# A change to a kernel

A Trainium2 kernel in raw Bass. Each change is traced through the code before it is run; then its result is given, and at the end why.

## The inputs

From the reference program:

~~~python
kernel_name = 'mk_flamingo_gated_d2_seqx_r4_fb84e5'
~~~

The reference program's inputs, by name, type and shape:

~~~text
x: float32 [16, 100, 512]
ctx_512: float32 [16, 361, 128]
g_xattn: float32 [2]
g_ffn: float32 [2]
L0_xattn_Wq: float32 [2048, 512]
L0_xattn_w_kc_q: float32 [16, 128, 384]
L0_xattn_w_kc_kv: float32 [16, 128, 128]
L0_xattn_W_qr: float32 [16, 384, 64]
L0_xattn_W_kr: float32 [16, 128, 64]
L0_xattn_Wo: float32 [512, 2048]
L0_ffn_w_gate: float32 [2048, 512]
L0_ffn_w_up: float32 [2048, 512]
L0_ffn_w_down: float32 [512, 2048]
L1_xattn_Wq: float32 [512, 512]
L1_xattn_Wkv_expand: float32 [1024, 128]
L1_xattn_Wout: float32 [512, 512]
L1_ffn_Wr: float32 [512, 7]
L1_ffn_br: float32 [7]
L1_ffn_gate_bias: float32 [7]
L1_ffn_Wup: float32 [7, 512, 512]
L1_ffn_bup: float32 [7, 512]
L1_ffn_Wgate: float32 [7, 512, 512]
L1_ffn_bgate: float32 [7, 512]
L1_ffn_Wdown: float32 [7, 512, 512]
L1_ffn_bdown: float32 [7, 512]
L1_ffn_Wsu: float32 [512, 512]
L1_ffn_bsu: float32 [512]
L1_ffn_Wsg: float32 [512, 512]
L1_ffn_bsg: float32 [512]
L1_ffn_Wsd: float32 [512, 512]
L1_ffn_bsd: float32 [512]
~~~

## The kernel

This version passes the check below. Parts that the changes do not touch are left out, as marked.

~~~python
from contextlib import ExitStack
import concourse.bass as bass
from concourse import mybir
from concourse.alu_op_type import AluOpType as ALU
F32 = mybir.dt.float32
F32R = mybir.dt.float32r
BF16 = mybir.dt.bfloat16
ACT = mybir.ActivationFunctionType
AX = mybir.AxisListType
B, S, D = 16, 100, 512
L, DC = 361, 128
LE = L + L % 2
KC = D // 128
EPS = 1e-5
H0, DK, CQ, R = 16, 128, 384, 64
PAIRS = H0 // 2
CB = CQ // 128
LC, LCN = 121, 3
HB = B // 2
HT = HB * S
NT = 400
GB = NT // S
W_Q, W_KC, W_R = 0, KC * 256, KC * 256 + 2 * CQ
W_KR = W_R + 2 * CB * 2 * R
W_KV = W_KR + DC
W_O = W_KV + 2 * DC
# ... lines 27 to 31 left out
        self.ident = self.sbuf("identity", [128, 128])
# ... lines 33 to 40 left out
        self.ps = ctx.enter_context(nc.psum_tensor("banks", [128, 8, 512], F32))
    def sbuf(self, name, shape, dt=F32, ctx=None):
        return (ctx or self.ctx).enter_context(self.nc.sbuf_tensor(name, shape, dt))
    def sem(self, name):
        s = self.nc.alloc_semaphore(name)
        self.stage_sems.append(s)
        return s
# ... lines 48 to 57 left out
def norm_stats_dve(dve, core, s, tiles):
# ... lines 59 to 68 left out
    steps = [
# ... lines 70 to 74 left out
        lambda: dve.scalar_tensor_tensor(out=m, in0=core.mv[:, lo:hi, 0], scalar=-1.0, in1=y,
                                         op0=ALU.mult, op1=ALU.mult),
    ]
    for k, step in enumerate(steps):
# ... lines 79 to 84 left out
def latent_attention(core, half, x_in, ctx_in, g_x, g_f, w_pack, rope_q, rope_k, first):
    nc, ps = core.nc, core.ps
# ... lines 87 to 89 left out
    with ExitStack() as own:
        def sb(name, shape, dt=F32):
            return core.sbuf(tag + name, shape, dt, own)
        def sem(name):
            return core.sem(tag + name)
        xth = sb("xn_t_high", [128, KC, HT], F32R)
        xtl = sb("xn_t_low", [128, KC, HT], F32R)
        kvh = sb("kv_t_high", [DC, HB, LE], F32R)
        kvl = sb("kv_t_low", [DC, HB, LE], F32R)
        kv = sb("kv_rows", [LC, HB, LCN, DC])
# ... lines 100 to 102 left out
        mh, ml = sb("wout_high", [DC, 2, D], F32R), sb("wout_low", [DC, 2, D], F32R)
        qh, ql = sb("q_high", [DK, 2, NT], F32R), sb("q_low", [DK, 2, NT], F32R)
        roped = sb("q_roped", [128, 2, 2, CB, NT])
        rank = sb("q_rank", [2 * R, NT])
        kh, kl = sb("qk_high", [DC, 2, HT], F32R), sb("qk_low", [DC, 2, HT], F32R)
        ch, cl = sb("ctx_high", [DC, 2, 2, S], F32R), sb("ctx_low", [DC, 2, 2, S], F32R)
        prob = sb("probs", [S, 4, LC * LCN])
        probt = sb("probs_t", [LC, 2, LCN, 2, S])
# ... lines 111 to 113 left out
        flat = roped[:, :, :, :, :].rearrange("p a b c n -> p (a b c n)")
        raw = flat[0:LC, 0:HB * LCN * DC].rearrange("p (b c d) -> p b c d", b=HB, c=LCN)
        trigk = wts[1][0:LC, 0:2 * LCN * DC].rearrange("p (t c d) -> p t c d", t=2, c=LCN)
        turned = wts[1][0:LC, 2 * LCN * DC:4 * LCN * DC].rearrange("p (i c d) -> p i c d", i=2, c=LCN)
        xn = [wts[1][0:S, 4 * LCN * DC + i * D:4 * LCN * DC + (i + 1) * D] for i in range(2)]
        ns = NormSems(core, tag)
# ... lines 120 to 126 stand in the diff
        w_high, w_split = sem("weights_high"), sem("weights_split")
        w0 = wts[0]
        parts0 = ((w0[:, W_Q:W_KC], wqh[:].rearrange("p k c -> p (k c)"), wql[:].rearrange("p k c -> p (k c)")),
                  (w0[:, W_KC:W_R], wch[:], wcl[:]))
        with nc.Block() as block:
            @block.sync
            def _(sp):
                if first:
                    sp.dma_start(core.x[:], x_in.rearrange("b s d -> s b d")).then_inc(x_loaded, 16)
                sp.wait_ge(pads_zero, 1)
                for c in range(LCN):
                    n = min(LC, L - c * LC)
                    sp.dma_start(raw[0:n, :, c, :],
                                 ctx_in[b0:b0 + HB, c * LC:c * LC + n, :].rearrange("b p d -> p b d")
                                 ).then_inc(kv_loaded, 16)
                sp.dma_start(w0[:], w_pack[0]).then_inc(w_in[0], 16)
            @block.scalar
            def _(act):
                act.dma_start(trigk, rope_k).then_inc(tabs, 16)
                act.dma_start(trig[:], rope_q).then_inc(tabs, 16)
                if first:
                    act.dma_start(core.gates[:, 0:2], g_x.rearrange("(a n) -> a n", a=1)
                                  .to_broadcast([128, 2])).then_inc(tabs, 16)
                    act.dma_start(core.gates[:, 2:4], g_f.rearrange("(a n) -> a n", a=1)
                                  .to_broadcast([128, 2])).then_inc(tabs, 16)
                    act.wait_ge(tabs, 64)
# ... lines 153 to 155 left out
                for i in range(HB):
                    act.wait_ge(x_t, i + 1)
                    act.copy(xth[:, :, i * S:(i + 1) * S],
                             ps[:, i % 2, 0:KC * S].rearrange("p (k s) -> p k s", k=KC)).then_inc(x_high, 1)
                    act.wait_ge(kv_t, i + 1)
                    act.copy(kvh[:, i, 0:L], ps[:, 2 + i % 2, 0:L]).then_inc(kv_high, 1)
                    if i == HB - 3:
                        act.wait_ge(w_in[0], 16)
                        for w, high, _low in parts0:
                            act.copy(high, w).then_inc(w_high, 1)
            @block.gpsimd
            def _(pool):
                pool.memset(raw[:, :, LCN - 1, :], 0.0).then_inc(pads_zero, 1)
                pool.memset(prob[:, :, L:LC * LCN], 0.0)
                pool.memset(kvh[:, :, L:LE].bitcast(F32), 0.0)
                pool.memset(kvl[:, :, L:LE].bitcast(F32), 0.0)
                if first:
                    pool.memset(core.zero[:], 0.0)
                    pool.memset(core.eps[:], EPS).then_inc(const_ready, 1)
                    pool.memset(core.ident[:], 0.0).then_inc(ident_zero, 1)
                    pool.wait_ge(ident_zero, 1)
                    pool.affine_select(out=core.ident[:], in_=core.ident[:], compare_op=ALU.not_equal,
                                       fill=1.0, base=0, pattern=[[-1, 128]],
                                       channel_multiplier=1).then_inc(ident_zero, 1)
                pool.wait_ge(tabs, 32 if not first else 64)
                pool.wait_ge(kv_loaded, 16 * LCN)
# ... lines 182 to 193 stand in the diff
                dve.tensor_tensor(xtl[:, :, i * S:(i + 1) * S],
                                  ps[:, i % 2, 0:KC * S].rearrange("p (k s) -> p k s", k=KC),
                                  xth[:, :, i * S:(i + 1) * S].bitcast(F32), ALU.subtract).then_inc(x_low, 1)
                dve.wait_ge(kv_high, i + 1)
                dve.tensor_tensor(kvl[:, i, 0:L], ps[:, 2 + i % 2, 0:L], kvh[:, i, 0:L].bitcast(F32),
                                  ALU.subtract).then_inc(kv_low, 1)
            @block.vector
            def _(dve):
# ... lines 202 to 208 stand in the diff
                                      core.nmr[:, t:t + 1], ALU.mult, ALU.add).then_inc(normed, 1)
                    if i >= 1:
                        low_parts(dve, i - 1)
                for k, (w, high, low) in enumerate(parts0):
                    dve.wait_ge(w_high, k + 1)
                    dve.tensor_tensor(low, w, high.bitcast(F32), ALU.subtract).then_inc(w_split, 1)
                low_parts(dve, HB - 1)
            @block.tensor
            def _(pe):
                if first:
                    pe.wait_ge(ident_zero, 2)
                for i in range(HB):
                    pe.wait_ge(normed, i + 1)
                    if i >= 2:
                        pe.wait_ge(x_low, i - 1)
                    for k in range(KC):
                        mm = pe.transpose(ps[:, i % 2, k * S:(k + 1) * S], xn[i % 2][:, k * 128:(k + 1) * 128],
                                          core.ident[0:S, 0:S])
                    mm.then_inc(x_t, 1)
                    pe.wait_ge(kv_roped, i + 1)
                    if i >= 2:
                        pe.wait_ge(kv_low, i - 1)
                    for c in range(LCN):
                        n = min(LC, L - c * LC)
                        mm = pe.transpose(ps[:, 2 + i % 2, c * LC:c * LC + n], kv[0:n, i, c, :],
                                          core.ident[0:n, 0:n])
# ... lines 235 to 244 left out
        o_psum, o_add = sem("out_psum"), sem("out_added")
        UNITS = 2 * (HT // NT)
# ... lines 247 to 257 left out
        def wview(par):
            w = wts[par]
            return dict(
# ... lines 261 to 263 left out
                kv=w[:, W_KV:W_O].rearrange("p (h d) -> p h d", h=2),
                o=w[:, W_O:W_ALL].rearrange("p (h d) -> p h d", h=2))
        with nc.Block() as block:
            @block.sync
            def _(sp):
                sp.dma_start(wts[1][:], w_pack[1]).then_inc(w_in[1], 16)
                with sp.Fori(1, PAIRS // 2) as i:
                    for par in range(2):
                        n = i * 2 + par
                        sp.wait_ge(k_psum, (n - 1) * UNITS)
                        sp.dma_start(wts[par][:], w_pack[n]).then_inc(w_in[par], 16)
            @block.gpsimd
            def _(pool):
                def split(n, i, par):
                    w = wview(par)
                    pool.wait_ge(w_in[par], (i + 1) * 16)
                    pool.wait_ge(a_psum, n * UNITS)
                    pool.tensor_tensor(wqh[:].rearrange("p k c -> p (k c)"), w["q"],
                                       core.zero[:, 0:1].to_broadcast([128, KC * 256]), ALU.add).then_inc(w_high, 1)
                    pool.wait_ge(w_high, n * 2 + 1)
                    pool.tensor_tensor(wql[:].rearrange("p k c -> p (k c)"), w["q"],
                                       wqh[:].rearrange("p k c -> p (k c)").bitcast(F32),
                                       ALU.subtract).then_inc(w_split, 1)
                    pool.wait_ge(b_psum, n * UNITS * CB)
                    pool.tensor_tensor(wch[:], w["kc"], core.zero[:, 0:1].to_broadcast([128, 2 * CQ]),
                                       ALU.add).then_inc(w_high, 1)
                    pool.wait_ge(w_high, n * 2 + 2)
                    pool.tensor_tensor(wcl[:], w["kc"], wch[:].bitcast(F32),
                                       ALU.subtract).then_inc(w_split, 1)
# ... lines 293 to 297 left out
            def _(pe):
# ... lines 299 to 373 left out
                def out(n, b):
# ... lines 375 to 383 left out
                    mm.then_inc(o_psum, 1)
# ... lines 385 to 388 left out
                def pair(n, i, par, last=False):
                    w = wview(par)
                    pe.wait_ge(w_in[par], (i + 1) * 16)
# ... lines 392 to 436 left out
            def _(act):
                def high(n, u):
                    act.wait_ge(a_psum, n * UNITS + u + 1)
                    if u >= 2:
                        act.wait_ge(b_psum, (n * UNITS + u - 1) * CB)
                    act.copy(qh[:, u % 2, :], ps[:, u % 2, 0:NT]).then_inc(a_high, 1)
                def rank_out(n, run):
                    act.wait_ge(c_psum, n * (UNITS // 2) + run + 1)
                    act.copy(rank[:], ps[:, C_BANKS[run], 0:NT]).then_inc(c_done, 1)
                def qk_high(n, run):
                    for h in range(2):
                        act.wait_ge(k_psum, n * UNITS + 2 * run + h + 1)
                        act.copy(kh[:, h, run * NT:(run + 1) * NT],
                                 ps[:, K_BANKS[run][h], 0:NT]).then_inc(k_high, 1)
# ... lines 451 to 454 left out
                def pair(n, last=False, early=True):
# ... lines 456 to 462 left out
                    for s in range(SLOTS):
# ... lines 464 to 472 left out
                        if s in range(MIX, MIX + ITEMS, 2):
                            b = (s - MIX) // 2
                            act.wait_ge(v_psum, n * HB + b + 1)
                            if b >= 2:
                                act.wait_ge(o_psum, n * HB + b - 1)
# ... lines 478 to 502 left out
            def _(dve):
                def low(n, u):
                    dve.wait_ge(a_high, n * UNITS + u + 1)
                    dve.tensor_tensor(ql[:, u % 2, :], ps[:, u % 2, 0:NT], qh[:, u % 2, :].bitcast(F32),
                                      ALU.subtract).then_inc(a_low, 1)
                def rope(n, u, c):
# ... lines 509 to 515 left out
                    for v in range(2):
                        dve.tensor_tensor(
# ... lines 518 to 520 left out
                            ALU.mult).then_inc(b_done, 1)
                def qk_low(n, run, h):
                    dve.wait_ge(k_high, n * UNITS + 2 * run + h + 1)
                    rs = slice(run * NT, (run + 1) * NT)
                    dve.tensor_tensor(kl[:, h, rs], ps[:, K_BANKS[run][h], 0:NT],
                                      kh[:, h, rs].bitcast(F32), ALU.subtract).then_inc(k_low, 1)
# ... lines 527 to 584 left out
DI = 2048
# ... lines 586 to 589 left out
def quantised_ffn(core, w_ffn):
    nc, ps = core.nc, core.ps
    tag = "qf_"
    GATE, UP, DOWN = range(3)
    with ExitStack() as own:
        def sb(name, shape, dt=F32):
            return core.sbuf(tag + name, shape, dt, own)
        def sem(name):
            return core.sem(tag + name)
        raw = sb("raw_weights", [128, 2, KC * DI])
# ... lines 600 to 769 left out
        o_psum, o_add = sem("out_psum"), sem("out_added")
        def pst(half):
            return ps[:, 4 + half, :].bitcast(BF16)[:, 0:IC // 2 * S].rearrange("p (k s) -> p k s", k=IC // 2)
        with nc.Block() as block:
            @block.tensor
            def _(pe):
# ... lines 776 to 785 left out
                def turn(t, par, first=False):
# ... lines 787 to 814 left out
            def _(act):
# ... lines 816 to 822 left out
                def turn(t, par):
# ... lines 824 to 841 left out
            def _(dve):
# ... lines 843 to 868 left out
                def add(t, par):
                    dve.wait_ge(o_psum, t + 1)
                    x = core.x[:, bass.ds(t, 1), :].rearrange("p t d -> p (t d)")
                    dve.scalar_tensor_tensor(out=x, in0=ps[0:S, 6 + par, :], scalar=oscale[:, par:par + 1],
                                             in1=x, op0=ALU.mult, op1=ALU.add).then_inc(o_add, 1)
# ... lines 874 to 891 left out
def causal_attention(core, ctx_in, w_att):
    nc, ps = core.nc, core.ps
    tag = "ca_"
    with ExitStack() as own:
        def sb(name, shape, dt=F32):
            return core.sbuf(tag + name, shape, dt, own)
        def sem(name):
            return core.sem(tag + name)
# ... lines 900 to 904 left out
        xth, xtl = sb("xn_t_high", [128, KC, NT], F32R), sb("xn_t_low", [128, KC, NT], F32R)
# ... lines 906 to 916 left out
        w_in, l_in, mask_zero, consts = sem("weights_in"), sem("latents_in"), sem("mask_zero"), sem("consts")
        w_high, w_low = sem("weights_high"), sem("weights_low")
        normed, x_t, x_high, x_low = sem("normed"), sem("x_transposed"), sem("x_high"), sem("x_low")
        l_now, l_t, l_out = sem("latents_moved"), sem("latents_transposed"), sem("latents_t_out")
# ... lines 921 to 926 left out
        o_psum, o_add = sem("out_psum"), sem("out_added")
# ... lines 928 to 930 left out
        with nc.Block() as block:
            @block.sync
            def _(sp):
                sp.dma_start(w[:], w_att).then_inc(w_in, 16)
# ... lines 935 to 943 left out
            def _(act):
                act.wait_ge(w_in, 16)
                for high, at in ((wqh, A_Q), (woh, A_O)):
                    act.copy(high[:].rearrange("p k d -> p (k d)"), w[:, at:at + KC * D]).then_inc(w_high, 1)
                norm_stats_act(act, core, ns, range(B))
            @block.vector
            def _(dve):
                norm_stats_dve(dve, core, ns, range(B))
                for k, (high, low, at) in enumerate(((wqh, wql, A_Q), (woh, wol, A_O))):
                    hv, lv = (a[:].rearrange("p k d -> p (k d)") for a in (high, low))
                    dve.wait_ge(w_high, k + 1)
                    dve.tensor_tensor(lv, w[:, at:at + KC * D], hv.bitcast(F32), ALU.subtract).then_inc(w_low, 1)
                dve.wait_ge(l_in, 16)
        with nc.Block() as block:
            @block.tensor
            def _(pe):
# ... lines 960 to 971 left out
                def turn(g, j):
# ... lines 973 to 989 left out
                def out(g, b):
# ... lines 991 to 997 left out
                    mm.then_inc(o_psum, 1)
                def turn_x(g, t):
                    pe.wait_ge(normed, g * GB + t + 1)
                    if t >= 2:
                        pe.wait_ge(x_low, g * GB + t - 1)
# ... lines 1003 to 1019 left out
                with pe.Fori(0, B // GB) as g:
# ... lines 1021 to 1026 left out
                    pe.wait_ge(l_out, g + 1)
# ... lines 1028 to 1031 left out
                    pe.wait_ge(x_low, g * GB + GB)
# ... lines 1033 to 1052 left out
            def _(act):
# ... lines 1054 to 1057 left out
                def keys(g, c):
                    act.wait_ge(k_psum, g * KC + c + 1)
                    for h in range(HPB):
                        hp = slice(h * HD, (h + 1) * HD)
                        act.copy(kt[hp, :, c, h, :],
                                 ps[hp, c % 2, 0:NT].rearrange("p (b s) -> p b s", b=GB)).then_inc(k_out, 1)
# ... lines 1064 to 1067 left out
                with act.Fori(0, B // GB) as g:
                    x_part(g, 0)
                    act.wait_ge(l_t, g + 1)
                    act.copy(latt[:].rearrange("p b s -> p (b s)"), ps[:, 4, 0:GB * S]).then_inc(l_out, 1)
# ... lines 1072 to 1082 left out
                    for s in range(SLOTS):
                        if 3 <= s < ITEMS + 3:
# ... lines 1085 to 1089 left out
                            act.copy(pt[:, b % 2, j % KC].rearrange("p h s -> p (h s)"),
                                     ps[0:S, 2 + j % 2, 0:NT]).then_inc(t_out, 1)
# ... lines 1092 to 1095 left out
                        if s >= PV_AT and (s - PV_AT) % KC == 0:
                            b = (s - PV_AT) // KC
                            act.wait_ge(m_psum, g * GB + b + 1)
                            if b >= 2:
                                act.wait_ge(o_psum, g * GB + b - 1)
# ... lines 1101 to 1103 left out
            def _(pool):
                with pool.Fori(0, B // GB) as g:
                    for s in range(ITEMS + 2):
                        if s >= 2:
                            k = (s - 2) % 4
                            pool.wait_ge(s_rec, g * ITEMS + s - 1)
                            pool.tensor_tensor(p[:, k], p[:, k], rs[:, k].unsqueeze(2).to_broadcast([S, HPB, S]),
                                               ALU.mult).then_inc(s_norm, 1)
                        if s < ITEMS:
                            k = s % 4
                            pool.wait_ge(s_max, g * ITEMS + s + 1)
                            pool.tensor_tensor(p[:, k], p[:, k], mx[:, k].unsqueeze(2).to_broadcast([S, HPB, S]),
                                               ALU.subtract).then_inc(s_sub, 1)
            @block.vector
            def _(dve):
                with dve.Fori(0, B // GB) as g:
                    for t in range(GB):
# ... lines 1121 to 1123 left out
                        dve.tensor_scalar(xn[:, t % 2, :], core.x[:, bass.ds(at, 1), :].rearrange("p t d -> p (t d)"),
                                          core.rstd[:, bass.ds(at, 1)], core.nmr[:, bass.ds(at, 1)],
                                          ALU.mult, ALU.add).then_inc(normed, 1)
                        if t == 0:
                            dve.tensor_copy(lats[:], lat[:, bass.ds(g * GB, GB), :]).then_inc(l_now, 1)
                        if t >= 1:
                            dve.wait_ge(x_high, g * GB + t)
                            dve.tensor_tensor(xtl[:, :, (t - 1) * S:t * S],
                                              ps[:, 2 + (t - 1) % 2, 0:KC * S].rearrange("p (k s) -> p k s", k=KC),
                                              xth[:, :, (t - 1) * S:t * S].bitcast(F32), ALU.subtract).then_inc(x_low, 1)
                    dve.wait_ge(x_high, g * GB + GB)
                    dve.tensor_tensor(xtl[:, :, (GB - 1) * S:],
                                      ps[:, 2 + (GB - 1) % 2, 0:KC * S].rearrange("p (k s) -> p k s", k=KC),
                                      xth[:, :, (GB - 1) * S:].bitcast(F32), ALU.subtract).then_inc(x_low, 1)
                    for s in range(SLOTS):
# ... lines 1139 to 1145 left out
                        if s < ITEMS:
                            k = s % 4
                            dve.wait_ge(s_psum, g * ITEMS + s + 1)
                            dve.tensor_tensor(p[:, k], ps[0:S, s % 2, 0:NT].rearrange("p (h s) -> p h s", h=HPB),
# ... lines 1150 to 1157 left out
                        if s >= PV_AT and (s - PV_AT) % KC == 0:
                            b = (s - PV_AT) // KC
                            dve.wait_ge(m_high, g * GB + b + 1)
                            dve.scalar_tensor_tensor(out=ol[:, b % 2].rearrange("p c s -> p (c s)"),
                                                     in0=ps[:, 5, 0:KC * S], scalar=core.gates[:, 1:2],
                                                     in1=oh[:, b % 2].rearrange("p c s -> p (c s)").bitcast(F32),
                                                     op0=ALU.mult, op1=ALU.subtract).then_inc(m_low, 1)
                        if s >= OUT_AT and (s - OUT_AT) % KC == 0:
                            b = (s - OUT_AT) // KC
                            dve.wait_ge(o_psum, g * GB + b + 1)
                            x = core.x[:, bass.ds(g * GB + b, 1), :].rearrange("p t d -> p (t d)")
                            dve.tensor_tensor(x, x, ps[0:S, 6 + b % 2, :], ALU.add).then_inc(o_add, 1)
E = 7
EA = E + 1
MATS = 3
UP, GATE, DOWN = range(MATS)
def expert_ffn(core, w_exp, b_exp, b_down, w_router, b_router, order):
    nc, ps = core.nc, core.ps
    tag = "ex_"
    with ExitStack() as own:
        def sb(name, shape, dt=F32):
            return core.sbuf(tag + name, shape, dt, own)
        def sem(name):
            return core.sem(tag + name)
        xth, xtl = sb("xn_t_high", [128, KC, B * S], F32R), sb("xn_t_low", [128, KC, B * S], F32R)
        raw = sb("raw_weights", [128, MATS, KC * D])
        wh, wl = sb("weights_high", [128, MATS, KC * D], F32R), sb("weights_low", [128, MATS, KC * D], F32R)
        bias, bias_now = sb("biases", [128, EA, 2, KC]), sb("biases_now", [128, 2, KC])
        pg = sb("gated_probs", [S, B, EA])
        uh, ul = sb("u_high", [128, KC, NT], F32R), sb("u_low", [128, KC, NT], F32R)
        u = sb("u", [128, KC, NT])
        sg, gm = sb("silu_gate", [128, 2, NT]), sb("g", [128, 2, NT])
        gh, gl = sb("g_high", [128, KC, NT], F32R), sb("g_low", [128, KC, NT], F32R)
        flat = u[:].rearrange("p k n -> p (k n)")
        xn = [flat[0:S, i * D:(i + 1) * D] for i in range(2)]
# ... lines 1193 to 1198 stand in the diff
        seq = sb("order", [S, E])
        logit, biased = sb("logits", [S, B, E]), sb("biased", [S, B, E])
        one, two, hit = sb("first", [S, B, E]), sb("second", [S, B, E]), sb("hit", [S, B, E])
        top = sb("top", [S, B])
        ns = NormSems(core, tag)
        w_in = [sem(f"weights_in{m}") for m in range(MATS)]
        small_in = sem("small_in")
        r_split = sem("router_split")
# ... lines 1207 to 1212 stand in the diff
        g_psum, g_silu, g_mul, g_high, g_low = sem("g_psum"), sem("g_silu"), sem("g_mul"), sem("g_high"), sem("g_low")
# ... lines 1214 to 1219 stand in the diff
                for dst, src in ((wr, w_router), (bias[:], b_exp), (bd, b_down),
                                 (br[:].rearrange("p a e -> p (a e)"), b_router.rearrange("(o a) e -> o (a e)", o=1).to_broadcast([S, 2 * E])),
                                 (seq[:], order.rearrange("(o e) -> o e", o=1).to_broadcast([S, E]))):
                    sp.dma_start(dst, src).then_inc(small_in, 16)
                for m in range(MATS):
# ... lines 1225 to 1235 stand in the diff
                    act.wait_ge(pg_t, k + 1)
                    act.copy(pgt[:, 4 * k:4 * k + 4, :].rearrange("p t s -> p (t s)"),
                             ps[0:EA, k, 0:4 * S]).then_inc(pg_out, 1)
            @block.vector
            def _(dve):
                norm_stats_dve(dve, core, ns, range(B))
                for t in range(B):
                    if t >= 2:
                        dve.wait_ge(x_t, t - 1)
                    dve.tensor_scalar(xn[t % 2], core.x[:, t, :], core.rstd[:, t:t + 1],
                                      core.nmr[:, t:t + 1], ALU.mult, ALU.add).then_inc(normed, 1)
                    if t >= 1:
                        dve.wait_ge(x_high, t)
                        dve.tensor_tensor(xtl[:, :, (t - 1) * S:t * S],
                                          ps[:, (t - 1) % 2, 0:KC * S].rearrange("p (k s) -> p k s", k=KC),
                                          xth[:, :, (t - 1) * S:t * S].bitcast(F32), ALU.subtract).then_inc(x_low, 1)
                    if t == 1:
                        dve.wait_ge(small_in, 80)
                        dve.tensor_copy(wrh[:], wr).then_inc(r_split, 1)
                        dve.wait_ge(r_split, 1)
                        dve.tensor_tensor(wrl[:], wr, wrh[:].bitcast(F32), ALU.subtract).then_inc(r_split, 1)
                dve.wait_ge(x_high, B)
# ... lines 1258 to 1264 stand in the diff
                    ins.then_inc(step_done, 1)
                    dve.wait_ge(step_done, done[0])
                wide = [S, B, E]
                tops = top[:].unsqueeze(2).to_broadcast(wide)
                seqs = seq[:].unsqueeze(1).to_broadcast(wide)
                step(dve.tensor_tensor(logit[:], ps[0:S, 2, 0:B * EA].rearrange("p (t e) -> p t e", t=B)[:, :, 0:E],
                                       br[:, 0, :].unsqueeze(1).to_broadcast(wide), ALU.add))
                step(dve.tensor_tensor(biased[:], logit[:], br[:, 1, :].unsqueeze(1).to_broadcast(wide), ALU.add))
                for which in (one, two):
                    step(dve.tensor_reduce(top[:], biased[:], AX.X, ALU.max))
                    step(dve.tensor_tensor(hit[:], biased[:], tops, ALU.is_equal))
                    step(dve.tensor_tensor(hit[:], hit[:], seqs, ALU.mult))
                    step(dve.tensor_reduce(top[:], hit[:], AX.X, ALU.max))
                    step(dve.tensor_tensor(which[:], hit[:], tops, ALU.is_equal))
                    step(dve.scalar_tensor_tensor(out=biased[:], in0=which[:], scalar=FAR, in1=biased[:],
                                                  op0=ALU.mult, op1=ALU.add))
                step(dve.tensor_tensor(one[:], one[:], two[:], ALU.add))
                step(dve.tensor_scalar(one[:], one[:], -FAR, FAR, ALU.mult, ALU.add))
                step(dve.tensor_tensor(logit[:], logit[:], one[:], ALU.add))
                step(dve.tensor_reduce(top[:], logit[:], AX.X, ALU.max))
                dve.tensor_tensor(hit[:], logit[:], tops, ALU.subtract).then_inc(d_exp, 1)
                dve.wait_ge(r_exp, 1)
                step(dve.tensor_reduce(top[:], hit[:], AX.X, ALU.add))
                step(dve.reciprocal(top[:], top[:]))
                step(dve.tensor_scalar(top[:], top[:], core.gates[0:S, 3:4], None, ALU.mult))
                dve.wait_ge(pg_done, 1)
# ... lines 1291 to 1305 stand in the diff
                        pe.wait_ge(x_low, t - 1)
                    for k in range(KC):
# ... lines 1308 to 1321 stand in the diff
                                      core.ident[0:S, 0:S])
                    if t % 4 == 3:
                        mm.then_inc(pg_t, 1)
                for t in range(B):
                    pe.wait_ge(pg_out, t // 4 + 1)
                    if t >= 4:
                        pe.wait_ge(b_add, t - 3)
                    pe.matmul(ps[0:S, 4 + t % 4, :], pgt[:, t, :], bd, start=True, stop=True).then_inc(b_psum, 1)
        RUNS = B // GB
        U = RUNS * KC
        def mat(w, m):
            return w[:, m, :].rearrange("p (k d) -> p k d", k=KC)
        with nc.Block() as block:
            @block.sync
            def _(sp):
                with sp.Fori(1, EA) as e:
                    for m in range(MATS):
                        sp.wait_ge(w_low, (e - 1) * MATS + m + 1)
                        load(sp, e, m)
            @block.tensor
            def _(pe):
                passes = ((0, 0), (0, 1), (1, 0))
                with pe.Fori(0, EA) as e:
                    for r in range(RUNS):
                        base = e * U + r * KC
                        if r == 0:
                            pe.wait_ge(w_low, e * MATS + UP + 1)
                        for c in range(KC):
                            if c >= 2:
                                pe.wait_ge(u_low, base + c - 1)
                            for k in range(KC):
                                for i, (a, x) in enumerate(passes):
                                    mm = pe.matmul(ps[:, c % 2, 0:NT],
                                                   mat((wh, wl)[a], UP)[:, k, c * 128:(c + 1) * 128],
                                                   (xth, xtl)[x][:, k, r * NT:(r + 1) * NT],
                                                   start=(k == 0 and i == 0), stop=(k == KC - 1 and i == 2))
                            mm.then_inc(u_psum, 1)
                        if r == 0:
                            pe.wait_ge(w_low, e * MATS + GATE + 1)
                        for c in range(KC):
                            if c >= 2:
                                pe.wait_ge(g_silu, base + c - 1)
                            for k in range(KC):
                                if c == 0:
                                    pe.wait_ge(u_low, base + k + 1)
                                for i, (a, x) in enumerate(passes):
                                    mm = pe.matmul(ps[:, 2 + c % 2, 0:NT],
                                                   mat((wh, wl)[a], GATE)[:, k, c * 128:(c + 1) * 128],
                                                   (uh, ul)[x][:, k, :],
                                                   start=(k == 0 and i == 0), stop=(k == KC - 1 and i == 2))
# ... lines 1372 to 1391 stand in the diff
                        if r == 0:
                            act.wait_ge(bias_ready, e + 1)
                        for c in range(KC):
                            act.wait_ge(u_psum, base + c + 1)
# ... lines 1396 to 1404 stand in the diff
                                if c >= 2:
                                    act.wait_ge(g_mul, base + c - 1)
                                act.activation(sg[:, c % 2, :], ps[:, 2 + c % 2, 0:NT], ACT.Silu,
                                               bias=bias_now[:, GATE, c:c + 1]).then_inc(g_silu, 1)
                            if c >= 1:
# ... lines 1410 to 1418 stand in the diff
            @block.gpsimd
            def _(pool):
                with pool.Fori(0, EA) as e:
                    for r in range(RUNS):
                        base = e * U + r * KC
                        for c in range(KC):
                            pool.wait_ge(u_low, base + c + 1)
                            pool.tensor_tensor(u[:, c, :], uh[:, c, :].bitcast(F32), ul[:, c, :].bitcast(F32),
                                               ALU.add).then_inc(u_sum, 1)
                        for c in range(KC):
                            pool.wait_ge(g_high, base + c + 1)
                            pool.tensor_tensor(gl[:, c, :], gm[:, c % 2, :], gh[:, c, :].bitcast(F32),
# ... lines 1431 to 1440 stand in the diff
                                    ).then_inc(bias_ready, 1)
                    for r in range(RUNS):
                        base = e * U + r * KC
                        if r == 0:
                            dve.wait_ge(bias_ready, e + 1)
                        for c in range(KC):
                            dve.wait_ge(u_high, base + c + 1)
                            dve.scalar_tensor_tensor(out=ul[:, c, :], in0=ps[:, c % 2, 0:NT],
# ... lines 1449 to 1457 stand in the diff
                            if c >= 2:
# ... lines 1459 to 1465 stand in the diff
                            dve.scalar_tensor_tensor(
# ... lines 1467 to 1474 stand in the diff
def store(core, out):
    stored = core.sem("stored")
    with core.nc.Block() as block:
        @block.sync
        def _(sp):
# ... lines 1480 to 1484 left out
        core = Core(nc, ctx)
# ... lines 1486 to 1499 left out
def layouts(np, inputs):
# ... lines 1501 to 1508 left out
    kv = a["L0_xattn_w_kc_kv"].reshape(PAIRS, 2, DK, DC).transpose(0, 2, 1, 3).reshape(PAIRS, 128, -1)
    wo = a["L0_xattn_Wo"].T.reshape(PAIRS, 2, DK, D).transpose(0, 2, 1, 3).reshape(PAIRS, 128, -1)
    arrays["w_pack"] = np.ascontiguousarray(np.concatenate([wq, kc, wr, kr, kv, wo], axis=2))
# ... lines 1512 to 1518 left out
    t = np.zeros((2, LCN * LC, DC), np.float32)
# ... lines 1520 to 1525 left out
    kv = a["L1_xattn_Wkv_expand"].T
# ... lines 1527 to 1553 left out
~~~

## The check

Each version is built for the chip and then run in the instruction-level simulator with its race detector on. The run must end, and the outputs must be finite and agree with the reference within bounds. A version can fail by a data race, a semaphore race, a deadlock, NaN or inf, wrong values, a read of memory that it has not written, or a refusal by the build. The simulator fills memory that was never written with NaN and refuses most reads of bytes that still belong to an earlier tile.

## Change 1, to the kernel above

~~~diff
--- before.py
+++ after.py
@@ -120,7 +120,7 @@
         x_loaded, const_ready = sem("x_loaded"), sem("const_ready")
         pads_zero, kv_loaded, tabs = sem("pads_zero"), sem("kv_loaded"), sem("tables_loaded")
         ident_zero = sem("ident_zero")
-        turn, kv_roped = sem("turn"), sem("kv_roped")
+        turn, kept, kv_roped = sem("turn"), sem("kept"), sem("kv_roped")
         kv_t, kv_high, kv_low = sem("kv_transposed"), sem("kv_high"), sem("kv_low")
         normed, x_t, x_high, x_low = sem("normed"), sem("x_transposed"), sem("x_high"), sem("x_low")
         w_in = [sem(f"weights_in{i}") for i in range(2)]
@@ -182,12 +182,12 @@
                 half_d = DC // 2
                 for i in range(HB):
                     t = turned[:, i % 2]
-                    pool.tensor_tensor(kv[:, i], raw[:, i], trigk[:, 0], ALU.mult).then_inc(turn, 1)
                     pool.tensor_tensor(t[:, :, 0:half_d], raw[:, i, :, half_d:DC],
                                        trigk[:, 1, :, 0:half_d], ALU.mult).then_inc(turn, 1)
                     pool.tensor_tensor(t[:, :, half_d:DC], raw[:, i, :, 0:half_d],
                                        trigk[:, 1, :, half_d:DC], ALU.mult).then_inc(turn, 1)
-                    pool.wait_ge(turn, 3 * (i + 1))
+                    pool.wait_ge(turn, 2 * (i + 1))
+                    pool.wait_ge(kept, i + 1)
                     pool.tensor_tensor(kv[:, i], kv[:, i], t, ALU.add).then_inc(kv_roped, 1)
             def low_parts(dve, i):
                 dve.wait_ge(x_high, i + 1)
@@ -202,7 +202,10 @@
                 if first:
                     dve.wait_ge(x_loaded, 16)
                 norm_stats_dve(dve, core, ns, tiles)
+                dve.wait_ge(tabs, 32 if not first else 64)
+                dve.wait_ge(kv_loaded, 16 * LCN)
                 for i, t in enumerate(tiles):
+                    dve.tensor_tensor(kv[:, i], raw[:, i], trigk[:, 0], ALU.mult).then_inc(kept, 1)
                     if i >= 2:
                         dve.wait_ge(x_t, i - 1)
                     dve.tensor_scalar(xn[i % 2], core.x[:, t, :], core.rstd[:, t:t + 1],
@@ -1193,6 +1196,7 @@
         sgf, gmf = sg[:].rearrange("p k n -> p (k n)"), gm[:].rearrange("p k n -> p (k n)")
         bd = gmf[0:EA, 0:D]
         pgt = flat[0:EA, 0:B * S].rearrange("p (t s) -> p t s", t=B)
+        lgt = flat[0:EA, 2 * D:2 * D + NT]
         wr = sgf[:, 0:KC * EA].rearrange("p (k e) -> p k e", k=KC)
         wrh, wrl = sb("router_high", [128, KC, EA], F32R), sb("router_low", [128, KC, EA], F32R)
         br = sb("router_bias", [S, 2, E])
@@ -1207,6 +1211,7 @@
         normed, x_t, x_high, x_low = sem("normed"), sem("x_transposed"), sem("x_high"), sem("x_low")
         r_psum, step_done, d_exp, r_exp = sem("router_psum"), sem("router_step"), sem("less_max"), sem("router_exp")
         pg_done, pg_t, pg_out, b_psum, b_add = sem("probs"), sem("probs_turned"), sem("probs_t_out"), sem("bias_psum"), sem("bias_added")
+        l_psum, l_out = sem("logits_psum"), sem("logits_out")
         w_high, w_low = sem("weights_high"), sem("weights_low")
         bias_ready = sem("bias_ready")
         u_psum, u_high, u_low, u_sum = sem("u_psum"), sem("u_high"), sem("u_low"), sem("u_sum")
@@ -1214,6 +1219,13 @@
         o_psum, o_add = sem("out_psum"), sem("out_added")
         def load(sp, e, m):
             sp.dma_start(raw[:, m, :], w_exp[e, m]).then_inc(w_in[m], 16)
+        def high(act, e, m):
+            act.wait_ge(w_in[m], (e + 1) * 16)
+            act.copy(wh[:, m, :], raw[:, m, :]).then_inc(w_high, 1)
+        def low(dve, e, m):
+            dve.wait_ge(w_high, e * MATS + m + 1)
+            dve.tensor_tensor(wl[:, m, :], raw[:, m, :], wh[:, m, :].bitcast(F32),
+                              ALU.subtract).then_inc(w_low, 1)
         with nc.Block() as block:
             @block.sync
             def _(sp):
@@ -1225,11 +1237,21 @@
                     load(sp, 0, m)
             @block.scalar
             def _(act):
+                def logits(r):
+                    act.wait_ge(l_psum, r + 1)
+                    if r >= 1:
+                        act.wait_ge(r_psum, r)
+                    act.copy(lgt, ps[0:EA, 4 + r, 0:NT]).then_inc(l_out, 1)
                 norm_stats_act(act, core, ns, range(B))
                 for t in range(B):
                     act.wait_ge(x_t, t + 1)
                     act.copy(xth[:, :, t * S:(t + 1) * S],
                              ps[:, t % 2, 0:KC * S].rearrange("p (k s) -> p k s", k=KC)).then_inc(x_high, 1)
+                    if t >= GB + 2 and t % GB == 2:
+                        logits(t // GB - 1)
+                logits(B // GB - 1)
+                high(act, 0, UP)
+                high(act, 0, GATE)
                 act.wait_ge(d_exp, 1)
                 act.activation(hit[:], hit[:], ACT.Exp).then_inc(r_exp, 1)
                 for k in range(4):
@@ -1258,7 +1280,7 @@
                 dve.tensor_tensor(xtl[:, :, (B - 1) * S:],
                                   ps[:, (B - 1) % 2, 0:KC * S].rearrange("p (k s) -> p k s", k=KC),
                                   xth[:, :, (B - 1) * S:].bitcast(F32), ALU.subtract).then_inc(x_low, 1)
-                dve.wait_ge(r_psum, B)
+                dve.wait_ge(r_psum, B // GB)
                 done = [0]
                 def step(ins):
                     done[0] += 1
@@ -1291,15 +1313,33 @@
                 dve.tensor_tensor(pg[:, :, 0:E], hit[:], tops, ALU.mult).then_inc(pg_done, 1)
                 dve.tensor_scalar(pg[:, :, E:EA], pg[:, :, E:EA], core.gates[0:S, 3:4], None,
                                   ALU.mult).then_inc(pg_done, 1)
+                low(dve, 0, UP)
                 for t in range(B):
                     dve.wait_ge(b_psum, t + 1)
                     dve.tensor_tensor(core.x[:, t, :], core.x[:, t, :], ps[0:S, 4 + t % 4, :],
                                       ALU.add).then_inc(b_add, 1)
+                    if t == B // 2:
+                        low(dve, 0, GATE)
             @block.gpsimd
             def _(pool):
                 pool.memset(pg[:], 1.0).then_inc(pg_done, 1)
             @block.tensor
             def _(pe):
+                def route(r):
+                    pe.wait_ge(r_split, 2)
+                    pe.wait_ge(x_low, (r + 1) * GB)
+                    for k in range(KC):
+                        for i, (a, m) in enumerate(((xth, wrh), (xth, wrl), (xtl, wrh))):
+                            mm = pe.matmul(ps[0:EA, 4 + r, 0:NT], m[:, k, :], a[:, k, r * NT:(r + 1) * NT],
+                                           start=(k == 0 and i == 0), stop=(k == KC - 1 and i == 2))
+                    mm.then_inc(l_psum, 1)
+                def turn_logits(r):
+                    pe.wait_ge(l_out, r + 1)
+                    for k in range(GB):
+                        t = r * GB + k
+                        mm = pe.transpose(ps[0:S, 2, t * EA:(t + 1) * EA], lgt[:, k * S:(k + 1) * S],
+                                          core.ident[0:EA, 0:EA])
+                    mm.then_inc(r_psum, 1)
                 for t in range(B):
                     pe.wait_ge(normed, t + 1)
                     if t >= 2:
@@ -1308,14 +1348,12 @@
                         mm = pe.transpose(ps[:, t % 2, k * S:(k + 1) * S], xn[t % 2][:, k * 128:(k + 1) * 128],
                                           core.ident[0:S, 0:S])
                     mm.then_inc(x_t, 1)
-                pe.wait_ge(r_split, 2)
-                pe.wait_ge(x_low, B)
-                for t in range(B):
-                    for k in range(KC):
-                        for i, (a, m) in enumerate(((xth, wrh), (xth, wrl), (xtl, wrh))):
-                            mm = pe.matmul(ps[0:S, 2, t * EA:(t + 1) * EA], a[:, k, t * S:(t + 1) * S], m[:, k, :],
-                                           start=(k == 0 and i == 0), stop=(k == KC - 1 and i == 2))
-                    mm.then_inc(r_psum, 1)
+                    if t >= GB + 1 and t % GB == 1:
+                        route(t // GB - 1)
+                    if t >= GB + 3 and t % GB == 3:
+                        turn_logits(t // GB - 1)
+                route(B // GB - 1)
+                turn_logits(B // GB - 1)
                 pe.wait_ge(pg_done, 3)
                 for t in range(B):
                     mm = pe.transpose(ps[0:EA, t // 4, t % 4 * S:(t % 4 + 1) * S], pg[:, t, :],
@@ -1372,20 +1410,17 @@
                             mm.then_inc(g_psum, 1)
                         if r == 0:
                             pe.wait_ge(w_low, e * MATS + DOWN + 1)
-                        for t in range(GB):
-                            for k in range(KC):
-                                if t == 0:
-                                    pe.wait_ge(g_low, base + k + 1)
+                        for k in range(KC):
+                            pe.wait_ge(g_low, base + k + 1)
+                            for t in range(GB):
                                 for i, (a, x) in enumerate(passes):
                                     mm = pe.matmul(ps[0:S, 4 + t, :], (gh, gl)[x][:, k, t * S:(t + 1) * S],
                                                    mat((wh, wl)[a], DOWN)[:, k, :],
                                                    start=(k == 0 and i == 0), stop=(k == KC - 1 and i == 2))
-                            mm.then_inc(o_psum, 1)
+                                if k == KC - 1:
+                                    mm.then_inc(o_psum, 1)
             @block.scalar
             def _(act):
-                def high(e, m):
-                    act.wait_ge(w_in[m], (e + 1) * 16)
-                    act.copy(wh[:, m, :], raw[:, m, :]).then_inc(w_high, 1)
                 def expert(e, last=False):
                     for r in range(RUNS):
                         base = e * U + r * KC
@@ -1396,9 +1431,9 @@
                             act.activation(uh[:, c, :], ps[:, c % 2, 0:NT], ACT.Identity,
                                            bias=bias_now[:, UP, c:c + 1]).then_inc(u_high, 1)
                         if r == 0:
-                            high(e, DOWN)
+                            high(act, e, DOWN)
                         if r == RUNS - 1 and not last:
-                            high(e + 1, UP)
+                            high(act, e + 1, UP)
                         for c in range(KC + 1):
                             if c < KC:
                                 act.wait_ge(g_psum, base + c + 1)
@@ -1410,9 +1445,7 @@
                                 act.wait_ge(g_mul, base + c)
                                 act.copy(gh[:, c - 1, :], gm[:, (c - 1) % 2, :]).then_inc(g_high, 1)
                         if r == RUNS - 1 and not last:
-                            high(e + 1, GATE)
-                high(0, UP)
-                high(0, GATE)
+                            high(act, e + 1, GATE)
                 with act.Fori(0, EA - 1) as e:
                     expert(e)
                 expert(EA - 1, True)
@@ -1431,10 +1464,6 @@
                                                ALU.subtract).then_inc(g_low, 1)
             @block.vector
             def _(dve):
-                def low(e, m):
-                    dve.wait_ge(w_high, e * MATS + m + 1)
-                    dve.tensor_tensor(wl[:, m, :], raw[:, m, :], wh[:, m, :].bitcast(F32),
-                                      ALU.subtract).then_inc(w_low, 1)
                 def expert(e, last=False):
                     dve.tensor_copy(bias_now[:].rearrange("p a c -> p (a c)"),
                                     bias[:, bass.ds(e, 1), :, :].rearrange("p e a c -> p (e a c)")
@@ -1449,9 +1478,9 @@
                                                      scalar=bias_now[:, UP, c:c + 1], in1=uh[:, c, :].bitcast(F32),
                                                      op0=ALU.add, op1=ALU.subtract).then_inc(u_low, 1)
                         if r == 0:
-                            low(e, DOWN)
+                            low(dve, e, DOWN)
                         if r == RUNS - 1 and not last:
-                            low(e + 1, UP)
+                            low(dve, e + 1, UP)
                         for c in range(KC):
                             dve.wait_ge(g_silu, base + c + 1)
                             dve.wait_ge(u_sum, base + c + 1)
@@ -1459,7 +1488,7 @@
                                 dve.wait_ge(g_low, base + c - 1)
                             dve.tensor_tensor(gm[:, c % 2, :], sg[:, c % 2, :], u[:, c, :], ALU.mult).then_inc(g_mul, 1)
                         if r == RUNS - 1 and not last:
-                            low(e + 1, GATE)
+                            low(dve, e + 1, GATE)
                         for t in range(GB):
                             dve.wait_ge(o_psum, base + t + 1)
                             x = core.x[:, r * GB + t, :]
@@ -1467,8 +1496,6 @@
                                 out=x, in0=ps[0:S, 4 + t, :],
                                 scalar=pg[:, r * GB + t, bass.ds(e, 1)],
                                 in1=x, op0=ALU.mult, op1=ALU.add).then_inc(o_add, 1)
-                low(0, UP)
-                low(0, GATE)
                 with dve.Fori(0, EA - 1) as e:
                     expert(e)
                 expert(EA - 1, True)
~~~

### Trace

1. Hunks in diff order.
- New semaphore `kept` in the latent stage.
- Pool drops the `kv[:, i]` product; `turn` now rises 2 per item and pool also waits `kept`.
- DVE waits `tabs` and `kv_loaded`, then writes `kv[:, i]` from `raw` and `trigk`.
- New view `lgt = flat[0:EA, 2 * D:2 * D + NT]` of `u`; new `l_psum`, `l_out`.
- `high`/`low` move to function scope with an engine argument.
- ACT in the first expert block gains `logits(r)`, `high(act, 0, UP)`, `high(act, 0, GATE)`.
- DVE waits `r_psum` for 4 instead of 16.
- DVE in that block gains `low(dve, 0, UP)` and `low(dve, 0, GATE)`.
- PE gains `route` (banks 4 to 7) and `turn_logits` (bank 2), replacing the direct router matmuls.
- The DOWN loop is turned to k outside, t inside, banks 4 to 7.
- Callers renamed; the second block's own UP and GATE splits for expert 0 removed.

2. `kv` product, data. DVE reads `raw[:, i]`, `trigk[:, 0]`, both [121, 3, 128], and writes `kv[:, i]` of the same shape, all SBUF and starting at partition 0. Does it see the padded rows? The pads are written by pool, which increments `pads_zero`; SP waits for that before the three loads, which take `kv_loaded` to 48; DVE waits `16 * LCN` = 48. So pads and loads both precede the read. `trigk` is one of two table DMAs (32), or of four when `first` (64); DVE waits for the full total, so no partial DMA count can satisfy it.

3. `kv` product, hand-over. Item 0: DVE `kept` 1; pool writes two halves of `t`, waits `turn` 2 and `kept` 1, adds into `kv[:, 0]`, `kv_roped` 1. Item 4: `turn` 10, `kept` 5. Item 7: `turn` 16, `kept` 8. Both semaphores have one producer engine each. PE reads after `kv_roped`. Item i of `kv` is never reused, so DVE running ahead harms nothing. `t` is reused two items later on the same pool queue; the `pool.wait_ge(turn, 2 * (i + 1))` of the item in between waits for products that pool issued after the add of item i, so the add of item i precedes the overwrite at i+2.

4. Can DVE now starve anyone? Iteration i gives `kept` i+1 and `normed` i+1 before `low_parts(dve, i - 1)`, which needs `x_high` i and `kv_high` i. `kv_high` i needs `kv_t` i, which needs `kv_roped` i, which needs `kept` i, already given. At i = 7, all needs are at 7; the last `low_parts(dve, 7)` needs `kept` 8, given. The new initial waits depend on DMAs and pool's early memset only. Closed. The later load into `wts[1]`, over `trigk`, is in the next block.

5. `lgt` overlap. `flat` has 4*400 = 1600 columns. `xn` holds 0 to 1024, `lgt` 1024 to 1424, `pgt` 0 to 1600. `xn` and `lgt` are disjoint. Does `pgt` overwrite `lgt` too early? `pgt` needs `pg_t`, PE having waited `pg_done` 3, DVE having waited `r_psum` 4, hence after the last `turn_logits` read. Closed.

6. `route` and `logits` loops. PE t = 5: `route(0)` waits `r_split` 2 (DVE at t = 1) and `x_low` 4 (DVE at t = 4; PE already needed `normed` 6, so DVE is past it). ACT t = 6: copies `xth`, then `logits(0)` waits `l_psum` 1. PE t = 7: transposes, increments `x_t` 8, then waits `l_out` 1. For PE to reach t = 7 it needs `normed` 8 and `x_low` 6; DVE gives these with `x_high` 6 and `x_t` 6, none behind `logits(0)`. No cycle.
Middle: PE t = 9 `route(1)` needs `x_low` 8; ACT t = 10 waits `l_psum` 2 and `r_psum` 1, given at PE t = 7; PE t = 11 turns. Then 13, 14, 15 for r = 2.
Last: `route(3)` waits `x_low` 16; ACT's t = 15 copy gives `x_high` 16 before its `logits(3)`, and DVE's tail gives `x_low` 16. `logits(3)` waits `r_psum` 3, given at PE t = 15. `turn_logits(3)` gives `r_psum` 4. Closed.

7. Router shapes. Stationary `m[:, k, :]` is [128, 8], moving `a[:, k, r * NT:(r + 1) * NT]` is [128, 400], both F32R and even; output `ps[0:8, 4 + r, 0:400]` fits one bank. The three products match the old ones with operands swapped, 12 matmuls with one start. The transpose takes [8, 100] with an [8, 8] identity to `ps[0:100, 2, t*8:(t+1)*8]`, t from 0 to 15, columns 0 to 127, the layout DVE reads. Sixteen fp32 transposes share bank 2: the Trainium skill on PSUM says starting a group clears bits and not data, and transposes do not accumulate, so earlier columns stay.

8. Bank conflicts. ACT reads bank 4+r after `l_psum`; PE next writes banks 0/1, then bank 5+r. Bias matmuls to banks 4 to 7 come after PE waited `l_out` 4. DVE touches bank 2 only after `r_psum` 4, all transposes done. `lgt` is rewritten only after `r_psum` r. Question answered by these waits.

9. Early splits. SP loads expert 0 into `raw` in the first block without a gate in the printed loop. ACT `high` waits `w_in[m]` 16; `w_high` is 1 for UP, 2 for GATE. DVE `low` waits 1 and 2; `w_low` 1 and 2; DOWN makes 3 in the next block. With `e = 0` PE waits 1, 2, 3 and SP reloads UP on `w_low` 1, after both readers. ACT reaches `high` before `d_exp`, needing only DMAs; DVE at t = 8 needs `w_high` 2, issued before `r_exp`. No cycle, and no double increment since the second block's calls are removed.

10. DOWN loop. Four groups are open together, but in banks 4, 5, 6, 7 separately, so one start does not clear another's bits. Is bank 7 written at k = 0 before DVE has read the previous run's value? PE first waits `g_low` base+1. That needs pool after `g_high`, ACT after `g_mul` base+1, and DVE issues that `g_mul` after all four `o_add` instructions of the previous run. The Trainium skill makes VectorE a strict FIFO with the next operation held for the pipeline to drain, so those PSUM reads are finished. The old code waited for `g_low` base+4 before banks 5 to 7, yet the weaker value suffices.

11. Overwriting `gh`/`gl`. ACT writes `gh` for the next run after a `g_mul` that follows DVE's wait for `o_psum` base+4. The last increment is at k = 3, t = 3, and matmuls complete in program order, so every read is over. `o_psum` rises t = 0..3 in order at k = 3, four per run, matching `base + t + 1`. Within a run, `g_low` base+k+1 covers both `gh[k]` and `gl[k]`, pool having waited `g_high`.

12. Weighing. The riskiest access is the k = 0 write to banks 5 to 7 under the weaker wait; it is closed by `pe.wait_ge(g_low, base + k + 1)` through `g_mul` after the adds. The `lgt` exchange closes with `act.wait_ge(r_psum, r)`. No fault was met; the forecast is a pass, with the residue in lines left out.

Verdict before the run: it passes the check (chance of passing: 88 in 100).

### Result

The version passed the check.

## Why change 1 passed

A near version failed with a data race:

~~~text
RaceCondition: Single-core race (core 0)
WRITE(ex_u) without proper synchronization with prior op WRITE(ex_u) which is Activation instruction #1279, but this WRITE is only synchronized with Activation instructions through #1278.
Prior Instruction I-10162 : ACT TensorCopy wait:S[ex_logits_psum]>=1 out=[dt.float32@ex_u_set:[[1600, 8], [1, 400]]] in=[dt.float32@banks_set+2048:[[4096, 8], [1, 400]]]  update:S[ex_logits_out]++1
[cut]
~~~

From that version to this one (the hunks that bear on the fault; one other is left out):

~~~diff
--- before.py
+++ after.py
@@ -1197,4 +1197,5 @@
         bd = gmf[0:EA, 0:D]
         pgt = flat[0:EA, 0:B * S].rearrange("p (t s) -> p t s", t=B)
+        lgt = flat[0:EA, 2 * D:2 * D + NT]
         wr = sgf[:, 0:KC * EA].rearrange("p (k e) -> p k e", k=KC)
         wrh, wrl = sb("router_high", [128, KC, EA], F32R), sb("router_low", [128, KC, EA], F32R)
@@ -1239,6 +1240,7 @@
                 def logits(r):
                     act.wait_ge(l_psum, r + 1)
-                    act.copy(pgt[:, r * GB:(r + 1) * GB, :].rearrange("p t s -> p (t s)"),
-                             ps[0:EA, 4 + r, 0:NT]).then_inc(l_out, 1)
+                    if r >= 1:
+                        act.wait_ge(r_psum, r)
+                    act.copy(lgt, ps[0:EA, 4 + r, 0:NT]).then_inc(l_out, 1)
                 norm_stats_act(act, core, ns, range(B))
                 for t in range(B):
@@ -1332,4 +1334,11 @@
                                            start=(k == 0 and i == 0), stop=(k == KC - 1 and i == 2))
                     mm.then_inc(l_psum, 1)
+                def turn_logits(r):
+                    pe.wait_ge(l_out, r + 1)
+                    for k in range(GB):
+                        t = r * GB + k
+                        mm = pe.transpose(ps[0:S, 2, t * EA:(t + 1) * EA], lgt[:, k * S:(k + 1) * S],
+                                          core.ident[0:EA, 0:EA])
+                    mm.then_inc(r_psum, 1)
                 for t in range(B):
                     pe.wait_ge(normed, t + 1)
@@ -1342,9 +1351,8 @@
                     if t >= GB + 1 and t % GB == 1:
                         route(t // GB - 1)
+                    if t >= GB + 3 and t % GB == 3:
+                        turn_logits(t // GB - 1)
                 route(B // GB - 1)
-                for t in range(B):
-                    pe.wait_ge(l_out, t // GB + 1)
-                    pe.transpose(ps[0:S, 2, t * EA:(t + 1) * EA], pgt[:, t, :],
-                                 core.ident[0:EA, 0:EA]).then_inc(r_psum, 1)
+                turn_logits(B // GB - 1)
                 pe.wait_ge(pg_done, 3)
                 for t in range(B):
~~~

The place most easily broken is the new ACT write of transposed logits while the normalised rows are still being produced. `xn` is two slices of `flat`, columns 0 to 1023 of `u` on partitions 0 to 99, and DVE keeps writing them until t = 15. `logits(0)` runs on ACT at t = 6. The line `lgt = flat[0:EA, 2 * D:2 * D + NT]` places it at columns 1024 to 1423, clear of both slices.

The near version copied to `pgt[:, r * GB:(r + 1) * GB, :]`. For r = 0 that is columns 0 to 399, inside `xn[0]`. The message names this copy: ACT, waiting `ex_logits_psum` >= 1, 8 by 400 out to `ex_u`. The other write is cut off. Likely it is DVE's `tensor_scalar` at t = 8, since `dve.wait_ge(x_high, t)` at t = 7 covers ACT only through the t = 6 copy, the instruction just before `logits(0)`.

Because all four r share `lgt`, reuse must come after its last reader, and `act.wait_ge(r_psum, r)`, met by `turn_logits`, covers that. `pgt` overwrites `lgt` only after `pg_t`, behind `r_psum` 4.

The deciding rule, that overlapping writes need a semaphore between engines, comes from the message and the skill; the column ranges come from the code.

The trace in hindsight. Step 5 decided it, with step 6 and step 8 on reuse.

Step 8, "PE next writes banks 0/1, then bank 5+r": `turn_logits(r)` writes bank 2 before bank 5+r, and after `route(3)` bank 2 is next; there is no bank 8. ACT's read stays safe because bank 2 is not 4+r.

Step 10, "with the next operation held for the pipeline to drain": the VectorE page says a next op that is not held starts earlier. The `o_add`-to-`g_mul` order there rests on the strict FIFO; no printed wait names `o_add`.

Step 9, "needing only DMAs": that holds for the `w_in` waits inside `high`, but ACT reaches them only after `logits(B // GB - 1)`, which waits `l_psum` 4 and `r_psum` 3. Step 6 closes those waits, so there is still no cycle.

The pass settles, for the checker, the DOWN reordering, the `kept` hand-over and the early splits; on a chip they are not run.

To carry over. When a write into an aliased scratch view moves earlier, into a phase where another view of that buffer is live, compare the column ranges of both views; if one slot is then reused, find the wait that covers its last reader.
